# A change to a kernel

A Trainium2 kernel in raw Bass. Each change is traced through the code before it is run; then its result is given, and at the end why.

## The inputs

The reference program's inputs, by name, type and shape:

~~~text
x: float32 [4, 512, 512]
ctx_2048: float32 [4, 512, 512]
mask_BxS2_bk0: bool [4, 512]
L0_attn_in_proj_w: float32 [2320, 512]
L0_attn_out_proj_w: float32 [512, 1024]
L0_attn_D: float32 [16]
L0_attn_dt_bias: float32 [16]
L0_attn_A_log: float32 [16]
L0_attn_bnorm_w: float32 [128]
L0_attn_cnorm_w: float32 [128]
L0_attn_ln_w: float32 [512]
L0_attn_ln_b: float32 [512]
L0_ffn_W_r: float32 [512, 1]
L0_ffn_b_r: float32 [1]
L0_ffn_W1: float32 [512, 2048]
L0_ffn_b1: float32 [2048]
L0_ffn_W2: float32 [2048, 512]
L0_ffn_b2: float32 [512]
L0_ffn_position_ids: int32 [4, 1024]
L0_ffn_cache_position: int32 [1024]
L1_attn_weight_qkv: float32 [768, 512]
L1_attn_weight_proj: float32 [512, 512]
L1_ffn_w1: float32 [1408, 512]
L1_ffn_w2: float32 [512, 1408]
L1_ffn_w3: float32 [1408, 512]
~~~

## The kernel

This version passes the check below. Parts that the changes do not touch are left out, as marked.

~~~python
from contextlib import ExitStack
import numpy as np
import concourse.bass as bass
from concourse import mybir
F32 = mybir.dt.float32
F32R = mybir.dt.float32r
BF16 = mybir.dt.bfloat16
U32 = mybir.dt.uint32
U8 = mybir.dt.uint8
ALU = mybir.AluOpType
ACT = mybir.ActivationFunctionType
AX = mybir.AxisListType
# ... lines 13 to 15 left out
P = 128
BATCH, SEQ, D = 4, 512, 512
NT = BATCH * SEQ // P
TPB = SEQ // P
KD = D // P
EPS = 1e-5
DI, DS, NH, HD = 1024, 128, 16, 64
DPROJ = 2 * DI + 2 * DS + NH
HG = 4
NG = NH // HG
SLOTS = 128
# ... lines 27 to 29 left out
AH, AKV, AHD = 16, 4, 32
# ... lines 31 to 41 left out
        self.engine, self.sig, self.seen = engine, sig, {}
    def wait_ge(self, name, count):
        if self.seen.get(name, 0) < count:
            self.engine.wait_ge(self.sig(name), count)
            self.seen[name] = count
# ... lines 47 to 52 left out
class Banks:
    def __init__(self, banks):
        self.banks, self.turn, self.n, self.of, self.let_go = banks, list(range(len(banks))), 0, {}, {}
    def claim(self, w, key, name, count):
        at = self.turn[self.n % len(self.turn)]
        self.n += 1
        if at in self.let_go:
            w.wait_ge(*self.let_go[at])
        self.let_go[at] = (name, count)
        self.of[key] = self.banks[at]
        return self.banks[at]
    def use(self, turn):
        self.turn, self.n = turn, 0
class Region:
    def __init__(self, nc, start, end):
        self.nc, self.at, self.end = nc, start, end
    def room(self, shape, dt):
        size = SIZE[dt]
        for extent in shape[1:]:
            size *= extent
        return -(-size // 32) * 32
    def one(self, name, shape, dt=F32):
        at, self.at = self.at, self.at + self.room(shape, dt)
        assert self.at <= self.end, (name, self.at, self.end)
        return self.nc.alloc_sbuf_tensor_at(name, list(shape), dt, offset=at)
    def ring(self, name, count, shape, dt=F32):
        return [self.one(f"{name}_{n}", shape, dt) for n in range(count)]
def decoder_kernel(nc, x_in, ctx_in, ctxT_in, mask_in, win_in, wout_in, d_in, dtb_in, alog_in, bw_in, cw_in,
                   lnw_in, lnb_in, wr_in, br_in, w1_in, b1_in, w2_in, b2_in, wqkv_in, wproj_in,
                   f1_in, f2_in, f3_in, out):
    with ExitStack() as top:
        signals = {}
        def sig(name):
            if name not in signals:
                signals[name] = top.enter_context(nc.semaphore(name))
            return signals[name]
        banks = Banks([top.enter_context(nc.psum_tensor(f"bank{i}", [P, 512], F32)) for i in range(8)])
        top_end = nc.sbuf_usable_end // 32 * 32
# ... lines 91 to 93 left out
        mhalf = fixed.one("mhalf", [P, 8])
        ph = Region(nc, fixed.at, top_end)
        win_hi, win_lo = (ph.one(n, [P, KD, DPROJ], F32R) for n in ("win_hi", "win_lo"))
        win_end = ph.at
        wout_hi, wout_lo = (ph.one(n, [P, DI // P, D], F32R) for n in ("wout_hi", "wout_lo"))
        lnw, lnb = ph.one("lnw", [P, KD]), ph.one("lnb", [P, KD])
        bw, cw, bcw = (ph.one(n, [P, 1]) for n in ("bw", "cw", "bcw"))
        dvec, dtb, nega = (ph.one(n, [P, NH]) for n in ("dvec", "dtb", "nega"))
# ... lines 102 to 104 left out
        a_mv = ph.ring("a_mv", 2, [P, TPB, 2])
        a_rs = ph.ring("a_rs", 2, [P, 6, TPB])
        un = ph.one("un", [P, D])
# ... lines 108 to 110 left out
        dt = ph.ring("dt", 2, [P, 4, NH])
        dth = ph.ring("dth", 2, [P, NH], F32R)
# ... lines 113 to 134 stand in the diff
            return ap.rearrange("p (h d) -> p h d", d=HD)
        def order_of(m):
            b, c = divmod(m, TPB)
            return 3 * b + c - 1, 3 * b + c
        rt = Region(nc, fixed.at, top_end)
        gathered_hi, gathered_lo = (rt.one(n, [P, KD, BATCH * SLOTS], F32R) for n in ("gathered_hi", "gathered_lo"))
        place_start = rt.at
        place = rt.ring("place", BATCH, [P, SEQ])
# ... lines 143 to 157 left out
        ph = Region(nc, rt.at, qtmp_start)
# ... lines 159 to 162 left out
        before = ph.one("before", [P, P])
        count = ph.one("count", [P, SLOTS])
# ... lines 165 to 173 left out
        wrow, spare = ph.one("wrow", [P, SEQ]), ph.one("spare", [P, SEQ])
# ... lines 175 to 178 left out
        ph = Region(nc, fin.at, qtmp_start)
# ... lines 180 to 206 left out
        at = spread("at", 1, [P, 3, BATCH * AH])[0]
# ... lines 208 to 248 left out
        def tensor_program(e):
# ... lines 250 to 260 left out
            def turn_un(i):
                bank = banks.claim(w, ("un", i), "uT_hi", i + 1)
                w.wait_ge("consts", 2)
                w.wait_ge("u_ready", i + 1)
                turn(bank, un, KD, ident).then_inc(sig("u_turned"), 1)
            def project(i, n):
                a, b = cuts[n]
                let_go = [("bc_scaled", i + 1), ("xs_ready", 2 * i + 1), ("xs_ready", 2 * i + 2),
                          ("z_ready", 2 * i + 1), ("z_ready", 2 * i + 2)][n]
                bank = banks.claim(w, ("proj", i, n), *let_go)
                w.wait_ge("win_lo", n + 1)
                w.wait_ge("uT_lo", i + 1)
                hi, lo = a_uT_hi[i % 2], a_uT_lo[i % 2]
                product(bank[:, 0:b - a], [pair for k in range(KD) for pair in thrice(
                    hi[:, k, :], lo[:, k, :], win_hi[:, k, a:b], win_lo[:, k, a:b])]).then_inc(sig("projected"), 1)
            def turn_bc(m):
                bank = banks.claim(w, ("bcT", m), "bcT_ready", m + 1)
                w.wait_ge("bc_scaled", m + 1)
                turn(bank, bc[m % 2], 2, ident).then_inc(sig("bc_turned"), 1)
# ... lines 280 to 286 stand in the diff
                e.matmul(bank[:, 2 * NH:3 * NH], ones[:], da, start=True, stop=True).then_inc(sig("sums_done"), 1)
            def pair(m):
                bank = banks.claim(w, ("pair", m), "cb_ready", m + 1)
                w.wait_ge("bcT_ready", m + 1)
                e.matmul(bank[:, 0:P], cb[:], cT[:], start=True, stop=True).then_inc(sig("pair_done"), 1)
# ... lines 292 to 298 stand in the diff
                    n = (2 * G + k) % 4
                    made = product(bank[:, k * 2 * P:(k + 1) * 2 * P],
                                   [(beyond_r[:], half[n][:].rearrange("p a b -> p (a b)")) for half in (da_hi, da_lo)])
# ... lines 302 to 311 left out
            def y_product(m, n):
                bank = banks.claim(w, ("y", m, n), "y_added", 2 * m + n + 1)
                w.wait_ge("xs_ready", 2 * m + 2)
                for j in range(NH // 2):
                    h = n * NH // 2 + j
                    w.wait_ge("w_ready", NG * m + h // HG + 1)
# ... lines 318 to 320 left out
            def state_product(m):
                if m % TPB == TPB - 1:
                    return
                _, si = order_of(m)
                for n in range(2):
                    bank = banks.claim(w, ("state", m, n), "state_ready", 2 * si + n + 1)
                    w.wait_ge("xs_weighted", si + 1)
                    e.matmul(bank[:], bc[m % 2][:, 0:DS], xs[m % 2][:, n * 512:(n + 1) * 512],
                             start=True, stop=True).then_inc(sig("state_done"), 1)
# ... lines 330 to 333 left out
            def mix_out(k):
                bank = banks.claim(w, ("out", k), "x_mixed", k + 1)
                w.wait_ge("win_lo", NP)
                w.wait_ge("yT_lo", 2 * k + 2)
                product(bank[:], [pair for c in range(DI // P) for pair in thrice(
# ... lines 339 to 347 stand in the diff
                    turn_bc(m)
                    sums(m)
                    decay(m, 0)
                if i + 1 < NT:
                    turn_un(i + 1)
# ... lines 353 to 358 stand in the diff
                if new:
                    project(i, 1)
                    project(i, 2)
                if mix:
# ... lines 363 to 370 left out
                if mix:
                    decay(m, 3)
                if new:
                    project(i, 4)
                if mix:
                    off_product(m, 1)
# ... lines 377 to 384 stand in the diff
                turn(bank, b_u[i % 2], KD, ident).then_inc(sig("u_turned"), 1)
            def scores(i):
                b = i // TPB
                bank = banks.claim(w, ("scores", i), "masked", i + 1)
# ... lines 389 to 397 left out
            def recall(i):
                b = i // TPB
                bank = banks.claim(w, ("read", i), "x_recalled", i + 1)
                w.wait_ge("pT_ready", i + 1)
                w.wait_ge(f"ctx_loaded_{b % 2}", 16 * (b // 2 + 1))
                t = pT[i % 2]
# ... lines 404 to 410 stand in the diff
                                       ident[:])
                made.then_inc(sig("route_turn"), 1)
            def positions(b):
                bank = banks.claim(w, ("pos", b), "route_step", 10 * b + 6)
# ... lines 415 to 419 left out
            def gather(b):
                bank = banks.claim(w, ("rows", b), "gathered_lo", b + 1)
                w.wait_ge("picked", b + 1)
                for k in range(KD):
                    made = product(bank[:, k * P:(k + 1) * P],
# ... lines 425 to 431 stand in the diff
                    turn_p(i - 2)
# ... lines 433 to 444 left out
            accs = [banks.claim(w, ("acc", b), "blk_ready", b + 1) for b in range(BATCH)]
# ... lines 446 to 452 stand in the diff
                for k in range(KD):
                    cols = slice(k * P, (k + 1) * P)
                    pairs += thrice(hi[:, cols], lo[:, cols], gathered_hi[:, k, :], gathered_lo[:, k, :])
# ... lines 456 to 513 left out
            def turn_bf16(key, src, n, ready, let_go, turned):
                for part, a in enumerate(range(0, n, 8)):
# ... lines 516 to 518 left out
                    half = bank[:].bitcast(BF16)
# ... lines 520 to 541 left out
            for n in range(NT + 5):
# ... lines 543 to 565 left out
                if n < NT:
# ... lines 567 to 584 stand in the diff
                                ALU.subtract, ALU.mult).then_inc(sig("u_ready"), 1)
            def low_uT(i):
                w.wait_ge("uT_hi", i + 1)
                e.tensor_tensor(a_uT_lo[i % 2][:].rearrange("p k n -> p (k n)"), un[:],
                                a_uT_hi[i % 2][:].bitcast(F32).rearrange("p k n -> p (k n)"),
                                ALU.subtract).then_inc(sig("uT_lo"), 1)
            def low_piece(n):
                w.wait_ge("win_hi", n + 1)
                hi, lo, _, _ = todo[n]
                e.tensor_tensor(lo, piece_view(n), hi.bitcast(F32), ALU.subtract).then_inc(sig("win_lo"), 1)
            def dt_raw(i):
# ... lines 596 to 603 stand in the diff
            def scale_bc(i):
                bank = banks.of["proj", i, 0]
                w.wait_ge("bc_rms", 2 * i + 2)
                for n in range(2):
# ... lines 608 to 625 stand in the diff
                if m % TPB:
# ... lines 627 to 630 left out
                w.wait_ge("mixer_consts", 2)
                e.tensor_scalar(cT[:], bank[:, P:2 * P], bcw[:], None, ALU.mult).then_inc(sig("bcT_ready"), 1)
            def mask_pair(m):
                w.wait_ge("consts", 6)
                w.wait_ge("pair_done", m + 1)
# ... lines 636 to 642 stand in the diff
                    h = q * HG + k * HG // 2
                    made = e.tensor_tensor(
                        da_hi[(2 * G + k) % 4][:], upto[:].unsqueeze(1).broadcast_to([P, HG // 2, P]),
                        dth[m % 2][:, h:h + HG // 2].bitcast(F32).unsqueeze(2).broadcast_to([P, HG // 2, P]),
                        ALU.mult)
                made.then_inc(sig("da_hi"), 1)
# ... lines 649 to 654 left out
            def scale_off(m, n):
# ... lines 656 to 658 left out
                half = NH // 2
# ... lines 660 to 678 left out
            def gate_z(i, n):
                part = zs[i % 2][:, n * 512:(n + 1) * 512]
                w.wait_ge("z_tanh", 2 * i + n + 1)
                e.scalar_tensor_tensor(out=part, in0=part, scalar=1.0, in1=banks.of["proj", i, 3 + n][:],
                                       op0=ALU.add, op1=ALU.mult).then_inc(sig("z_ready"), 1)
# ... lines 684 to 692 left out
            def add_state(m):
                b, c = divmod(m, TPB)
                if c == TPB - 1:
                    return
                _, si = order_of(m)
                for n in range(2):
                    bank, part = banks.of["state", m, n], state[:, n * 512:(n + 1) * 512]
                    w.wait_ge("state_done", 2 * si + n + 1)
                    if c:
                        w.wait_ge("state_decayed", 2 * b + c)
                        e.tensor_tensor(part, part, bank[:], ALU.add).then_inc(sig("state_ready"), 1)
                    else:
                        if b:
                            w.wait_ge("off_done", 6 * b)
                        e.tensor_copy(part, bank[:]).then_inc(sig("state_ready"), 1)
            def low_yT(k, n):
                cols = slice(n * 512, (n + 1) * 512)
                w.wait_ge("yT_hi", 2 * k + n + 1)
                e.tensor_tensor(yT_lo[:, cols], banks.of["yT", k, n][:], yT_hi[:, cols].bitcast(F32),
                                ALU.subtract).then_inc(sig("yT_lo"), 1)
            def add_mixed(k):
                w.wait_ge("x_scaled", k + 1)
                w.wait_ge("out_done", k + 1)
                e.scalar_tensor_tensor(out=x[k][:], in0=banks.of["out", k][:], scalar=0.5, in1=x[k][:],
# ... lines 717 to 749 stand in the diff
                    spread_hi(m, 2)
                    weigh_pair(m, 1)
                    spread_hi(m, 3)
                if old:
                    low_yT(k, 0)
                if mix:
# ... lines 756 to 788 stand in the diff
                    w.wait_ge(done, n)
                e.tensor_scalar(tmp.bitcast(U32), val.bitcast(U32), 0x7F800000, None, ALU.bitwise_and).then_inc(
                    sig("vector_step"), 1)
                w.wait_ge("vector_step", own.next())
                e.tensor_scalar(tmp, tmp, 2.0 ** -6, 1.5 * 2.0 ** 20, ALU.max, ALU.mult).then_inc(
                    sig("vector_step"), 1)
                w.wait_ge("vector_step", own.next())
                e.tensor_tensor(val, val, tmp, ALU.add).then_inc(sig("vector_step"), 1)
                w.wait_ge("vector_step", own.next())
                e.tensor_tensor(val, val, tmp, ALU.subtract).then_inc(sig(done), 1)
# ... lines 799 to 830 left out
                e.scalar_tensor_tensor(out=x[i][:], in0=banks.of["read", i][:], scalar=sm[i % 3][:, 5:6], in1=x[i][:],
                                       op0=ALU.mult, op1=ALU.add).then_inc(sig("x_recalled"), 1)
# ... lines 833 to 835 left out
            def weigh(i):
# ... lines 837 to 843 left out
                w.wait_ge("small_loaded", 176)
                w.wait_ge("vector_step", own.next())
                e.tensor_tensor_reduce(spare[:], u, wr[:], 1.0, 0.0, ALU.mult, ALU.add,
                                       r[:, 2, c:c + 1]).then_inc(sig("vector_step"), 1)
                dotted.append(own.next())
            def weights_done(b):
                wc = route[b][:, 2, :]
                w.wait_ge("vector_step", dotted[TPB * b + TPB - 1])
# ... lines 852 to 858 stand in the diff
                    made = e.tensor_scalar(spare[:], wrow[:], wc[:, c:c + 1], None, ALU.is_ge, ALU.add,
# ... lines 860 to 867 left out
                for c in range(1, TPB):
                    w.wait_ge("route_step", 10 * b + 1 + c)
                    e.tensor_tensor(acc[:, c:c + 1], acc[:, c - 1:c], sel[:, c - 1:c], ALU.add).then_inc(
                        sig("route_step"), 1)
            def pick_slots(b):
                r = route[b]
                mean, rstd, sel, acc, pos = (r[:, n, :] for n in (0, 1, 4, 5, 6))
# ... lines 875 to 878 left out
                e.tensor_scalar(pos, pos, -1.0, None, ALU.add).then_inc(sig("route_step"), 1)
# ... lines 880 to 886 left out
                e.tensor_scalar(acc, sel, -1.0, 1.0, ALU.mult, ALU.add).then_inc(sig("route_step"), 1)
# ... lines 888 to 890 left out
                e.scalar_tensor_tensor(out=mean, in0=mean, scalar=-1.0, in1=rstd, op0=ALU.mult,
                                       op1=ALU.mult).then_inc(sig("route_step"), 1)
                w.wait_ge("route_step", 10 * b + 10)
# ... lines 894 to 900 stand in the diff
                flat = wq[:, b].rearrange("p k n -> p (k n)")
# ... lines 902 to 970 left out
            def ternary_done(n):
                w.wait_ge("vector_step", own.next())
                dst = (f1, f3, f2)[n][:].rearrange("p a b -> p (a b)")
# ... lines 974 to 1018 left out
            def attend_softmax(n):
                s = n % BATCH
                raw, low, expd = (at[:, k, 0:(s + 1) * AH] for k in range(3))
# ... lines 1022 to 1035 left out
            def attend_weights(n):
                s = n % BATCH
                raw, low, expd = (at[:, k, 0:(s + 1) * AH] for k in range(3))
# ... lines 1039 to 1179 left out
                    for k in range(4 * n + 4, 4 * n + 8):
                        add_routed(k)
# ... lines 1182 to 1192 stand in the diff
            def high_uT(i):
                bank = banks.of["un", i]
                w.wait_ge("small_loaded", 112)
                w.wait_ge("u_turned", i + 1)
                if i >= 2:
                    w.wait_ge("projected", 5 * (i - 1))
                for k in range(KD):
                    for dst in (a_uT_hi[i % 2][:, k, :], un[:, k * P:(k + 1) * P]):
                        made = e.activation(dst, bank[:, k * P:(k + 1) * P], ACT.Identity, bias=lnb[:, k:k + 1],
                                            scale=lnw[:, k:k + 1])
                made.then_inc(sig("uT_hi"), 1)
            def square_bc(i):
                bank = banks.of["proj", i, 0]
                w.wait_ge("projected", 5 * i + 1)
                if i >= 2:
                    w.wait_ge("bc_scaled", i - 1)
                    w.wait_ge("bc_turned", i - 1)
                    w.wait_ge("state_done", 2 * state_count(i - 2))
                for n in range(2):
                    made = e.activation(bc[i % 2][:, n * DS:(n + 1) * DS], bank[:, n * DS:(n + 1) * DS], ACT.Square,
                                        accum_out=sq[i % 2][:, n:n + 1])
# ... lines 1214 to 1220 stand in the diff
                w.wait_ge("dt_log", 3 * i + 2)
                e.activation(lg, lg, ACT.Ln, bias=1.0).then_inc(sig("dt_log"), 1)
            def keep_xs(i, n):
                w.wait_ge("projected", 5 * i + 2 + n)
                if i >= 2:
                    w.wait_ge("y_done", 2 * (i - 2) + 2)
                    w.wait_ge("y_skip", i - 1)
                    w.wait_ge("state_done", 2 * state_count(i - 2))
                e.activation(xs[i % 2][:, n * 512:(n + 1) * 512], banks.of["proj", i, 1 + n][:], ACT.Copy).then_inc(
                    sig("xs_ready"), 1)
            def tanh_z(i, n):
                w.wait_ge("projected", 5 * i + 4 + n)
                if i >= 2:
                    w.wait_ge("y_gated", 2 * (i - 2) + 2)
                e.activation(zs[i % 2][:, n * 512:(n + 1) * 512], banks.of["proj", i, 3 + n][:], ACT.Tanh,
                             scale=0.5).then_inc(sig("z_tanh"), 1)
            def exp_sums(m):
                w.wait_ge("sums_done", m + 1)
                if m >= 2:
                    w.wait_ge("state_decayed", decay_count(m - 2))
                    w.wait_ge("off_scaled", 2 * off_count(m - 2))
                    w.wait_ge("xs_weighted", state_count(m - 2))
                e.activation(ex[m % 2][:].rearrange("p a h -> p (a h)"), banks.of["sums", m][:, 0:3 * NH],
                             ACT.Exp).then_inc(sig("ex_ready"), 1)
            def exp_decay(m, q):
                G = NG * m + q
# ... lines 1247 to 1295 stand in the diff
                    exp_decay(m, 2)
                if new:
                    tanh_z(i, 0)
                if mix:
                    exp_decay(m, 3)
# ... lines 1301 to 1304 left out
            def keep_uT(i):
# ... lines 1306 to 1308 left out
                e.activation(b_uT[i % 2][:], banks.of["u", i][:], ACT.Copy).then_inc(sig("uT_hi"), 1)
# ... lines 1310 to 1314 left out
            def keep_pT(i):
# ... lines 1316 to 1318 left out
                e.activation(pT[i % 2][:], banks.of["p", i][:], ACT.Copy).then_inc(sig("pT_ready"), 1)
            def keep_row(b):
# ... lines 1321 to 1335 stand in the diff
                    keep_pT(i - 2)
# ... lines 1337 to 1352 left out
            def high_half(m, f):
# ... lines 1354 to 1356 left out
                e.activation(half_hi[m][f % 2][:], wchunk[m][f % WCHUNKS][:], ACT.Copy).then_inc(
                    sig(f"half_hi_{m}"), 1)
            def gelu(f):
                w.wait_ge("small_loaded", 176)
# ... lines 1361 to 1367 left out
                e.activation(hT_hi[f % 2][:], c_h[f % 2][:], ACT.Copy).then_inc(sig("hT_hi"), 1)
            def keep_x(i):
                b, c = divmod(i, TPB)
                w.wait_ge("kept_ready", b + 1)
# ... lines 1372 to 1378 stand in the diff
            high_half(1, 0)
# ... lines 1380 to 1391 left out
            e.activation(wqkv_hi[:], wqkv[:], ACT.Copy).then_inc(sig("wqkv_hi"), 1)
# ... lines 1393 to 1405 left out
            def exp_keys(n):
                low, expd = (at[:, k, 0:(n % BATCH + 1) * AH] for k in (1, 2))
# ... lines 1408 to 1455 left out
        def gpsimd_program(e):
            w = Waits(e, sig)
            def diagonal(ap, start, op, pattern, slope, fill, name, n):
                e.memset(ap, start).then_inc(sig(name), 1)
# ... lines 1460 to 1470 stand in the diff
                e.tensor_scalar(r1, var, EPS, 1.0, ALU.add, ALU.mult).then_inc(sig("stat_step"), 1)
                w.wait_ge("stat_step", n + 1)
                e.tensor_tensor(r1, r1, half, ALU.pow).then_inc(sig("stat_step"), 1)
                w.wait_ge("stat_step", n + 2)
                e.tensor_tensor(tmp, r1, r1, ALU.mult).then_inc(sig("stat_step"), 1)
                w.wait_ge("stat_step", n + 3)
                e.tensor_tensor(tmp, tmp, var, ALU.mult).then_inc(sig("stat_step"), 1)
                w.wait_ge("stat_step", n + 4)
                e.tensor_scalar(r2, tmp, EPS, 1.0, ALU.add, ALU.mult).then_inc(sig("stat_step"), 1)
                w.wait_ge("stat_step", n + 5)
                e.tensor_tensor(r2, r2, half, ALU.pow).then_inc(sig("stat_step"), 1)
                w.wait_ge("stat_step", n + 6)
                e.tensor_tensor(rr, r1, r2, ALU.mult).then_inc(sig("stat_step"), 1)
                e.tensor_scalar(gain, r1, 1.0, 1.0, ALU.add, ALU.mult).then_inc(sig("stat_step"), 1)
                e.tensor_tensor(shift, mean, r1, ALU.mult).then_inc(sig("stat_step"), 1)
                w.wait_ge("stat_step", n + 9)
                e.tensor_scalar(shift, shift, -1.0, 1.0, ALU.mult, ALU.mult).then_inc(sig("stat_step"), 1)
            def root_bc(i):
                s = sq[i % 2]
                w.wait_ge("bc_squared", i + 1)
# ... lines 1491 to 1499 stand in the diff
                    h = q * HG + k * HG // 2
                    made = e.tensor_tensor(
                        da_lo[(2 * G + k) % 4][:], upto[:].unsqueeze(1).broadcast_to([P, HG // 2, P]),
                        dt[m % 2][:, 3, h:h + HG // 2].unsqueeze(2).broadcast_to([P, HG // 2, P]), ALU.mult)
                made.then_inc(sig("da_lo"), 1)
            def skip_y(m):
                w.wait_ge("xs_ready", 2 * m + 2)
# ... lines 1507 to 1513 stand in the diff
                if m % TPB == 0:
# ... lines 1515 to 1519 left out
                e.tensor_tensor(y[m % 2][:, cols], y[m % 2][:, cols], off[:], ALU.add).then_inc(sig("y_off"), 1)
# ... lines 1521 to 1530 left out
            e.memset(mhalf[:], -0.5).then_inc(sig("consts"), 1)
            diagonal(upto[:], 1.0, ALU.is_ge, 1, -1, 0.0, "consts", 4)
# ... lines 1533 to 1541 stand in the diff
                if new:
# ... lines 1543 to 1556 stand in the diff
                e.tensor_scalar(mv[:, 2:3], mv[:, 1:2], EPS, 1.0, ALU.add, ALU.mult).then_inc(sig(name), 1)
                w.wait_ge(name, 2 * n + 1)
                e.tensor_tensor(mv[:, 2:3], mv[:, 2:3], mhalf[:, 0:1], ALU.pow).then_inc(sig(name), 1)
            def hide_masked(b):
# ... lines 1561 to 1563 left out
                e.tensor_scalar(hide[b % 2][:], mk[b % 2][:], -1.0, 1e30, ALU.add, ALU.mult).then_inc(
# ... lines 1565 to 1684 left out
                    attend_last(a)
# ... lines 1686 to 1697 stand in the diff
                else:
# ... lines 1699 to 1703 left out
                e.dma_start(mk[b % 2][:], mask_in[b:b + 1, :].broadcast_to([P, SEQ])).then_inc(
# ... lines 1705 to 1708 left out
            def load_chunk(f):
                for m, src in enumerate((w1_in, w2_in)):
                    if f >= WCHUNKS:
                        w.wait_ge(f"half_lo_{m}", f - WCHUNKS + 1)
                    e.dma_start(wchunk[m][f % WCHUNKS][:], src[:, f, :]).then_inc(
                        sig(f"wchunk{m}_{f % WCHUNKS}"), 16)
            def load_stage(n):
# ... lines 1716 to 1734 stand in the diff
            e.dma_start(wr[:], wr_in.broadcast_to([P, D])).then_inc(sig("small_loaded"), 16)
            e.dma_start(br[:], br_in.broadcast_to([P, 1])).then_inc(sig("small_loaded"), 16)
            load_memory(1)
            e.dma_start(b1[:], b1_in).then_inc(sig("small_loaded"), 16)
            e.dma_start(b2[:], b2_in.broadcast_to([P, D])).then_inc(sig("small_loaded"), 16)
# ... lines 1740 to 1765 left out
def kernel(**inputs):
# ... lines 1767 to 1803 left out
    for n, a in laid.items():
        a = np.ascontiguousarray(a)
        arrays[n + "_in"] = a
        args.append(nc.dram_tensor(n + "_in", a.shape, mybir.dt.from_np(a.dtype), kind="ExternalInput").ap())
# ... lines 1808 to 1811 left out
~~~

## The check

Each version is built for the chip and then run in the instruction-level simulator with its race detector on. The run must end, and the outputs must be finite and agree with the reference within bounds. A version can fail by a data race, a semaphore race, a deadlock, NaN or inf, wrong values, a read of memory that it has not written, or a refusal by the build. The simulator fills memory that was never written with NaN and refuses most reads of bytes that still belong to an earlier tile. The race detector takes semaphore waits and drains, with what follows from them, as order. Queue order serves between TensorE's matmuls and transposes, except in the row-tile case below; on another engine it does not order a compute instruction's write after an earlier compute instruction's read, whatever the distance. It also counts as data races, when nothing orders them, two engines on one PSUM bank and 32-partition quadrant, reads included; two matmuls from different row tiles of one tiling mode into one bank and quadrant; and two Pool instructions in which different Q7 cores both read or both write the same 16 partitions, the cores being counted from each operand's start partition. A wait on an engine's compute instruction covers its earlier compute instructions. Most reads of SBUF or PSUM bytes last written under another tensor's name are refused, padding included.

## Change 1, to the kernel above

~~~diff
--- before.py
+++ after.py
@@ -113,22 +113,29 @@
         cb, cT = ph.one("cb", [P, P]), ph.one("cT", [P, P])
         xs, zs = ph.ring("xs", 2, [P, DI]), ph.ring("zs", 2, [P, DI])
         ex = ph.ring("ex", 2, [P, 3, NH])
+        land_at = [ph.at]
         da_hi, da_lo = (ph.ring(n, 4, [P, HG // 2, P], F32R) for n in ("da_hi", "da_lo"))
-        pieces_at = [ph.at]
+        land_at.append(ph.at)
         wgt = ph.ring("wgt", NG, [P, HG, P])
-        pieces_at.append(ph.at)
+        land_at.append(ph.at)
         y = ph.ring("y", 2, [P, DI])
+        land_at.append(ph.at)
+        yT_hi, yT_lo = ph.one("yT_hi", [P, DI], F32R), ph.one("yT_lo", [P, DI], F32R)
         off = ph.one("off", [P, 512])
-        yT_hi, yT_lo = ph.one("yT_hi", [P, DI], F32R), ph.one("yT_lo", [P, DI], F32R)
         state = ph.one("state", [P, DI])
-        piece = [Region(nc, at, top_end).one(f"piece_{n}", [P, KD * 512]) for n, at in enumerate(pieces_at)]
+        land = [Region(nc, at, top_end).one(f"land_{n}", [P, KD * 512]) for n, at in enumerate(land_at)]
         cuts = [(2 * DI, DPROJ), (DI, DI + 512), (DI + 512, 2 * DI), (0, 512), (512, DI)]
         todo = [(win_hi[:, :, a:b], win_lo[:, :, a:b], win_in[:, :, a:b], b - a) for a, b in cuts]
         todo += [(wout_hi[:, a:a + KD, :], wout_lo[:, a:a + KD, :], wout_in[:, a:a + KD, :], D)
                  for a in range(0, DI // P, KD)]
         NP = len(todo)
+        lands = [0, 1, 2, 3, 0, 2, 3]
+        rounds = [lands[:n].count(lands[n]) for n in range(NP)]
+        groups = [(0, 0, 1), (0, 1, TPB)] + [(b, 0, TPB) for b in range(1, BATCH)]
+        def group_of(i):
+            return min(i, 1) if i < TPB else i // TPB + 1
         def piece_view(n):
-            return piece[n % 2][:, 0:KD * todo[n][3]].rearrange("p (k n) -> p k n", k=KD)
+            return land[lands[n]][:, 0:KD * todo[n][3]].rearrange("p (k n) -> p k n", k=KD)
         def heads(ap, a, b):
             return ap[:, a:b].unsqueeze(2).broadcast_to([P, b - a, HD])
         def by_head(ap):
@@ -280,7 +287,7 @@
             def sums(m):
                 bank = banks.claim(w, ("sums", m), "ex_ready", m + 1)
                 w.wait_ge("consts", 8)
-                w.wait_ge("dt_step", 5 * m + 5)
+                w.wait_ge("dt_step", 6 * m + 6)
                 da = dt[m % 2][:, 2, :]
                 e.matmul(bank[:, 0:NH], upto[:], da, start=True, stop=True)
                 e.matmul(bank[:, NH:2 * NH], beyond[:], da, start=True, stop=True)
@@ -292,7 +299,7 @@
             def decay(m, q):
                 G = NG * m + q
                 bank = banks.claim(w, ("decay", G), "decay_exp", G + 1)
-                w.wait_ge("mixer_consts", 3)
+                w.wait_ge("mixer_consts", 1)
                 w.wait_ge("da_hi", G + 1)
                 w.wait_ge("da_lo", G + 1)
                 for k in range(2):
@@ -339,9 +346,15 @@
                     yT_hi[:, c * P:(c + 1) * P], yT_lo[:, c * P:(c + 1) * P], wout_hi[:, c, :],
                     wout_lo[:, c, :])]).then_inc(sig("out_done"), 1)
             turn_un(0)
-            for i in range(NT + 2):
+            project(0, 0)
+            project(0, 1)
+            project(0, 2)
+            turn_un(1)
+            project(0, 3)
+            project(0, 4)
+            for i in range(1, NT + 2):
                 m, k = i - 1, i - 2
-                new, mix, old = i < NT, 0 <= m < NT, 0 <= k
+                new, mix, old = i < NT, m < NT, 0 <= k
                 if new:
                     project(i, 0)
                 if mix:
@@ -353,6 +366,7 @@
                 if mix:
                     pair(m)
                 if old:
+                    state_product(m - 1)
                     turn_y(k, 0)
                 if mix:
                     decay(m, 1)
@@ -377,8 +391,6 @@
                     y_product(m, 1)
                 if old:
                     mix_out(k)
-                if mix:
-                    state_product(m)
             def turn_u(i):
                 bank = banks.claim(w, ("u", i), "uT_hi", NT + i + 1)
                 w.wait_ge("u_ready", NT + i + 1)
@@ -404,7 +416,7 @@
                 product(bank[:], [(t[:, k * P:(k + 1) * P], ctx[b % 2][:, k, :]) for k in range(TPB)]).then_inc(
                     sig("recalled"), 1)
             def spread_weights(b):
-                bank = banks.claim(w, ("row", b), "row_ready", b + 1)
+                bank = banks.claim(w, ("row", b), "route_kept", 3 * b + 1)
                 w.wait_ge("weighed", b + 1)
                 for c in range(TPB):
                     made = e.transpose(bank[:, c * P:(c + 1) * P], route[b][:, 2, c:c + 1].broadcast_to([P, P]),
@@ -425,7 +437,7 @@
                                    [(u3[b % 2][:, c, k * P:(k + 1) * P], pick[:, c, :]) for c in range(TPB)])
                 made.then_inc(sig("route_turn"), 1)
             def turn_pick(b):
-                bank = banks.claim(w, ("place", b), "placed", b + 1)
+                bank = banks.claim(w, ("place", b), "route_kept", 3 * b + 3)
                 turn(bank, pick[:].rearrange("p c s -> p (c s)"), TPB, ident).then_inc(sig("route_turn"), 1)
             for i in range(NT + 2):
                 if 2 <= i:
@@ -446,7 +458,7 @@
             banks.use([(banks.n + k) % 8 for k in range(8 - BATCH)])
             def ffn_up(f):
                 bank = banks.claim(w, ("up", f), "gelu", f + 1)
-                w.wait_ge("placed", BATCH)
+                w.wait_ge("route_kept", 3 * BATCH)
                 w.wait_ge("half_lo_0", f + 1)
                 hi, lo = half_hi[0][f % 2], half_lo[0][f % 2]
                 pairs = []
@@ -567,18 +579,22 @@
                     qkv_product(n)
         def vector_program(e):
             w, own = Waits(e, sig), Steps()
-            def a_stats(b):
-                w.wait_ge(f"x_loaded_{b}", 64)
-                for c in range(TPB):
+            def a_stats(g):
+                b, first, end = groups[g]
+                if g:
+                    w.wait_ge(f"x_loaded_{b}", 64 - 16 * first)
+                else:
+                    w.wait_ge("x_first", 16)
+                for c in range(first, end):
                     made = e.bn_stats(a_st[:, c, :], x[b * TPB + c][:])
                 made.then_inc(sig("vector_step"), 1)
                 w.wait_ge("vector_step", own.next())
-                for c in range(TPB):
+                for c in range(first, end):
                     made = e.bn_aggr(a_mv[b % 2][:, c, :], a_st[:, c, :])
                 made.then_inc(sig("a_moments"), 1)
             def normal(i):
                 b, c = divmod(i, TPB)
-                w.wait_ge("stat_step", 10 * b + 10)
+                w.wait_ge("stat_step", 10 * group_of(i) + 10)
                 if i:
                     w.wait_ge("uT_lo", i)
                 e.tensor_scalar(un[:], x[i][:], a_mv[b % 2][:, c, 0:1], a_rs[b % 2][:, 2, c:c + 1],
@@ -596,8 +612,11 @@
                 bank = banks.of["proj", i, 0]
                 w.wait_ge("small_loaded", 112)
                 w.wait_ge("bc_squared", i + 1)
+                if i:
+                    w.wait_ge("dt_step", 6 * i)
                 if i >= 2:
                     w.wait_ge("sums_done", i - 1)
+                    w.wait_ge("da_hi", NG * (i - 1))
                     w.wait_ge("da_lo", NG * (i - 1))
                 e.tensor_tensor(dt[i % 2][:, 0, :], bank[:, 2 * DS:2 * DS + NH], dtb[:], ALU.add).then_inc(
                     sig("dt_step"), 1)
@@ -608,18 +627,6 @@
                     made = e.tensor_scalar(bc[i % 2][:, n * DS:(n + 1) * DS], bank[:, n * DS:(n + 1) * DS],
                                            sq[i % 2][:, 2 + n:3 + n], None, ALU.mult)
                 made.then_inc(sig("bc_scaled"), 1)
-            def dt_rest(i):
-                raw, lg, da, low = (dt[i % 2][:, n, :] for n in range(4))
-                w.wait_ge("dt_log", 3 * i + 3)
-                e.scalar_tensor_tensor(out=da, in0=raw, scalar=0.0, in1=lg, op0=ALU.max, op1=ALU.add).then_inc(
-                    sig("dt_step"), 1)
-                w.wait_ge("mixer_consts", 1)
-                w.wait_ge("dt_step", 5 * i + 2)
-                e.tensor_tensor(da, da, nega[:], ALU.mult).then_inc(sig("dt_step"), 1)
-                w.wait_ge("dt_step", 5 * i + 3)
-                e.tensor_copy(dth[i % 2][:], da).then_inc(sig("dt_step"), 1)
-                w.wait_ge("dt_step", 5 * i + 4)
-                e.tensor_tensor(low, da, dth[i % 2][:].bitcast(F32), ALU.subtract).then_inc(sig("dt_step"), 1)
             def turned_bc(m):
                 bank = banks.of["bcT", m]
                 w.wait_ge("bc_turned", m + 1)
@@ -636,7 +643,7 @@
                 e.tensor_tensor(cb[:], banks.of["pair", m][:, 0:P], upto[:], ALU.mult).then_inc(sig("cb_ready"), 1)
             def spread_hi(m, q):
                 G = NG * m + q
-                w.wait_ge("dt_step", 5 * m + 5)
+                w.wait_ge("dt_step", 6 * m + 6)
                 if G >= 2:
                     w.wait_ge("decay_summed", G - 1)
                 for k in range(2):
@@ -717,33 +724,42 @@
                                        op0=ALU.mult, op1=ALU.add).then_inc(sig("x_mixed"), 1)
             a_stats(0)
             normal(0)
-            w.wait_ge("nega_exp", 1)
-            e.tensor_scalar(nega[:], nega[:], -1.0, None, ALU.mult).then_inc(sig("mixer_consts"), 1)
-            e.tensor_tensor(bcw[:], bw[:], cw[:], ALU.mult).then_inc(sig("mixer_consts"), 1)
+            low_piece(0)
+            low_uT(0)
+            low_piece(1)
+            a_stats(1)
+            low_piece(2)
             w.wait_ge("consts", 8)
             e.tensor_copy(beyond_r[:], beyond[:]).then_inc(sig("mixer_consts"), 1)
-            low_piece(0)
-            low_uT(0)
-            for i in range(NT + 2):
+            w.wait_ge("small_loaded", 112)
+            e.tensor_tensor(bcw[:], bw[:], cw[:], ALU.mult).then_inc(sig("mixer_consts"), 1)
+            normal(1)
+            dt_raw(0)
+            scale_bc(0)
+            low_piece(3)
+            low_piece(4)
+            low_uT(1)
+            gate_z(0, 0)
+            gate_z(0, 1)
+            low_piece(5)
+            for i in range(1, NT + 2):
                 m, k = i - 1, i - 2
-                new, mix, old = i < NT, 0 <= m < NT, 0 <= k
+                new, mix, old = i < NT, m < NT, 0 <= k
                 if i + 1 < NT:
                     normal(i + 1)
-                if i == 0:
-                    low_piece(1)
                 if mix:
                     spread_hi(m, 0)
                     turned_bc(m)
+                if old:
+                    add_state(m - 1)
                 if new:
                     dt_raw(i)
                 if mix:
                     spread_hi(m, 1)
                 if new:
                     scale_bc(i)
-                    dt_rest(i)
-                if i == 0:
-                    low_piece(2)
-                    low_piece(3)
+                if i == 1:
+                    low_piece(6)
                 if mix:
                     mask_pair(m)
                     weigh_pair(m, 0)
@@ -756,33 +772,25 @@
                     scale_off(m, 0)
                 if i + 1 < NT:
                     low_uT(i + 1)
-                if i == 0:
-                    low_piece(4)
                 if mix:
                     weigh_pair(m, 2)
                     gate_y(m, 0)
                 if new:
                     gate_z(i, 0)
-                if i == 0:
-                    low_piece(5)
                 if mix:
                     weigh_pair(m, 3)
                 if old:
                     low_yT(k, 1)
                 if new:
                     gate_z(i, 1)
-                if i == 0:
-                    low_piece(6)
                 if mix:
                     scale_off(m, 1)
                     gate_y(m, 1)
                     decay_state(m)
-                if i + 2 < NT and (i + 2) % TPB == 0:
-                    a_stats((i + 2) // TPB)
+                if i + 3 < NT and (i + 3) % TPB == 0:
+                    a_stats((i + 3) // TPB + 1)
                 if old:
                     add_mixed(k)
-                if mix:
-                    add_state(m)
             dotted = []
             def to_fp8(val, tmp, done, n):
                 if n:
@@ -852,7 +860,7 @@
                 e.tensor_scalar(wc, wc, br[:], None, ALU.add).then_inc(sig("weighed"), 1)
             def select(b):
                 wc, cnt, sel, acc = (route[b][:, n, :] for n in range(2, 6))
-                w.wait_ge("row_ready", b + 1)
+                w.wait_ge("route_kept", 3 * b + 1)
                 w.wait_ge("weighed", b + 1)
                 w.wait_ge("vector_step", dotted[-1])
                 for c in range(TPB):
@@ -894,7 +902,7 @@
                 e.tensor_scalar(rstd, rstd, 1.0, None, ALU.add).then_inc(sig("kept_ready"), 1)
             def low_gathered(b):
                 slots = slice(b * SLOTS, (b + 1) * SLOTS)
-                w.wait_ge("gathered_hi", b + 1)
+                w.wait_ge("route_kept", 3 * b + 2)
                 e.tensor_tensor(gathered_lo[:, :, slots], banks.of["rows", b][:].rearrange("p (k s) -> p k s", k=KD),
                                 gathered_hi[:, :, slots].bitcast(F32), ALU.subtract).then_inc(sig("gathered_lo"), 1)
             def memory_limits(b):
@@ -1182,11 +1190,11 @@
         def scalar_program(e):
             w = Waits(e, sig)
             def high_piece(n):
-                w.wait_ge(f"piece_{n % 2}", 16 * (n // 2 + 1))
+                w.wait_ge(f"land_{lands[n]}", 16 * (rounds[n] + 1))
                 e.activation(todo[n][0], piece_view(n), ACT.Copy).then_inc(sig("win_hi"), 1)
             def scale_x(i):
                 b, c = divmod(i, TPB)
-                w.wait_ge("stat_step", 10 * b + 10)
+                w.wait_ge("stat_step", 10 * group_of(i) + 10)
                 w.wait_ge("u_ready", i + 1)
                 e.activation(x[i][:], x[i][:], ACT.Identity, bias=a_rs[b % 2][:, 4, c:c + 1],
                              scale=a_rs[b % 2][:, 3, c:c + 1]).then_inc(sig("x_scaled"), 1)
@@ -1214,7 +1222,7 @@
                 made.then_inc(sig("bc_squared"), 1)
             def log_dt(i):
                 raw, lg = dt[i % 2][:, 0, :], dt[i % 2][:, 1, :]
-                w.wait_ge("dt_step", 5 * i + 1)
+                w.wait_ge("dt_step", 6 * i + 1)
                 e.activation(lg, raw, ACT.Abs).then_inc(sig("dt_log"), 1)
                 w.wait_ge("dt_log", 3 * i + 1)
                 e.activation(lg, lg, ACT.Exp, scale=-1.0).then_inc(sig("dt_log"), 1)
@@ -1247,49 +1255,57 @@
                 if m:
                     w.wait_ge("y_done", 2 * (m - 1) + q // 2 + 1)
                 else:
-                    w.wait_ge("win_lo", NP)
+                    w.wait_ge("win_lo", 2)
                 w.wait_ge("decay_summed", G + 1)
                 e.activation(wgt[q][:].rearrange("p a b -> p (a b)"), banks.of["decay", G][:], ACT.Exp).then_inc(
                     sig("decay_exp"), 1)
             def high_yT(k, n):
                 w.wait_ge("y_turned", 2 * k + n + 1)
-                w.wait_ge("out_done", k)
+                if k:
+                    w.wait_ge("out_done", k)
+                else:
+                    w.wait_ge("win_lo", NP)
                 e.activation(yT_hi[:, n * 512:(n + 1) * 512], banks.of["yT", k, n][:], ACT.Copy).then_inc(
                     sig("yT_hi"), 1)
-            w.wait_ge("small_loaded", 112)
-            e.activation(nega[:], nega[:], ACT.Exp).then_inc(sig("nega_exp"), 1)
             high_piece(0)
-            scale_x(0)
             high_uT(0)
             high_piece(1)
-            for i in range(NT + 2):
+            high_piece(2)
+            square_bc(0)
+            e.activation(nega[:], nega[:], ACT.Exp).then_inc(sig("nega_exp"), 1)
+            log_dt(0)
+            high_piece(3)
+            keep_xs(0, 0)
+            high_piece(4)
+            high_uT(1)
+            scale_x(0)
+            scale_x(1)
+            keep_xs(0, 1)
+            tanh_z(0, 0)
+            tanh_z(0, 1)
+            high_piece(5)
+            for i in range(1, NT + 2):
                 m, k = i - 1, i - 2
-                new, mix, old = i < NT, 0 <= m < NT, 0 <= k
+                new, mix, old = i < NT, m < NT, 0 <= k
+                if mix:
+                    exp_sums(m)
                 if i + 1 < NT:
                     scale_x(i + 1)
+                if mix:
+                    exp_decay(m, 0)
                 if new:
                     square_bc(i)
-                if mix:
-                    exp_sums(m)
-                if i == 0:
-                    high_piece(2)
-                    high_piece(3)
+                if i == 1:
+                    high_piece(6)
                 if new:
                     log_dt(i)
-                if mix:
-                    exp_decay(m, 0)
                 if i + 1 < NT:
                     high_uT(i + 1)
-                if i == 0:
-                    high_piece(4)
                 if mix:
                     exp_decay(m, 1)
                 if new:
                     keep_xs(i, 0)
                     keep_xs(i, 1)
-                if i == 0:
-                    high_piece(5)
-                    high_piece(6)
                 if old:
                     high_yT(k, 0)
                 if mix:
@@ -1321,15 +1337,15 @@
                 w.wait_ge("route_turn", 4 * b + 1)
                 if b:
                     w.wait_ge("route_step", 10 * (b - 1) + 1)
-                e.activation(wrow[:], banks.of["row", b][:], ACT.Copy).then_inc(sig("row_ready"), 1)
+                e.activation(wrow[:], banks.of["row", b][:], ACT.Copy).then_inc(sig("route_kept"), 1)
             def high_gathered(b):
                 w.wait_ge("route_turn", 4 * b + 3)
                 e.activation(gathered_hi[:, :, b * SLOTS:(b + 1) * SLOTS],
                              banks.of["rows", b][:].rearrange("p (k s) -> p k s", k=KD), ACT.Copy).then_inc(
-                    sig("gathered_hi"), 1)
+                    sig("route_kept"), 1)
             def keep_place(b):
                 w.wait_ge("route_turn", 4 * b + 4)
-                e.activation(place[b][:], banks.of["place", b][:], ACT.Copy).then_inc(sig("placed"), 1)
+                e.activation(place[b][:], banks.of["place", b][:], ACT.Copy).then_inc(sig("route_kept"), 1)
             w.wait_ge("x_mixed", NT)
             for i in range(NT + 2):
                 if 2 <= i:
@@ -1372,7 +1388,7 @@
                 e.activation(x[i][:], x[i][:], ACT.Identity, bias=route[b][:, 0, c:c + 1],
                              scale=route[b][:, 1, c:c + 1]).then_inc(sig("x_kept"), 1)
             w.wait_ge("gathered_lo", BATCH)
-            w.wait_ge("placed", BATCH)
+            w.wait_ge("route_kept", 3 * BATCH)
             high_half(0, 0)
             high_half(0, 1)
             gelu(0)
@@ -1460,11 +1476,12 @@
                 w.wait_ge(name, n + 1)
                 e.affine_select(out=ap, in_=ap, compare_op=op, fill=fill, base=0, pattern=[[pattern, P]],
                                 channel_multiplier=slope).then_inc(sig(name), 1)
-            def stats(b):
-                r1, r2, rr, gain, shift, tmp = (a_rs[b % 2][:, n, :] for n in range(6))
-                mean, var = a_mv[b % 2][:, :, 0], a_mv[b % 2][:, :, 1]
-                half, n = mhalf[:, 0:TPB], 10 * b
-                w.wait_ge("a_moments", b + 1)
+            def stats(g):
+                b, first, end = groups[g]
+                r1, r2, rr, gain, shift, tmp = (a_rs[b % 2][:, n, first:end] for n in range(6))
+                mean, var = a_mv[b % 2][:, first:end, 0], a_mv[b % 2][:, first:end, 1]
+                half, n = mhalf[:, 0:end - first], 10 * g
+                w.wait_ge("a_moments", g + 1)
                 if b >= 2:
                     w.wait_ge("u_ready", TPB * (b - 1))
                     w.wait_ge("x_scaled", TPB * (b - 1))
@@ -1491,9 +1508,26 @@
                 e.tensor_scalar(s[:, 0:2], s[:, 0:2], 1.0 / DS, EPS, ALU.mult, ALU.add).then_inc(sig("bc_rms"), 1)
                 w.wait_ge("bc_rms", 2 * i + 1)
                 e.tensor_tensor(s[:, 2:4], s[:, 0:2], mhalf[:, 0:2], ALU.pow).then_inc(sig("bc_rms"), 1)
+            def decay_logs(i):
+                raw, lg, da, low = (dt[i % 2][:, n, :] for n in range(4))
+                w.wait_ge("dt_log", 3 * i + 3)
+                if i >= 2:
+                    w.wait_ge("sums_done", i - 1)
+                    w.wait_ge("da_hi", NG * (i - 1))
+                e.tensor_scalar(da, raw, 0.0, -1.0, ALU.max, ALU.mult).then_inc(sig("dt_step"), 1)
+                w.wait_ge("dt_step", 6 * i + 2)
+                e.tensor_tensor(da, da, lg, ALU.subtract).then_inc(sig("dt_step"), 1)
+                w.wait_ge("nega_exp", 1)
+                w.wait_ge("dt_step", 6 * i + 3)
+                e.tensor_tensor(da, da, nega[:], ALU.mult).then_inc(sig("dt_step"), 1)
+                w.wait_ge("dt_step", 6 * i + 4)
+                e.tensor_copy(dth[i % 2][:], da).then_inc(sig("dt_step"), 1)
+                w.wait_ge("dt_step", 6 * i + 5)
+                e.tensor_tensor(low, da, dth[i % 2][:].bitcast(F32), ALU.subtract).then_inc(sig("dt_step"), 1)
             def spread_lo(m, q):
                 G = NG * m + q
-                w.wait_ge("dt_step", 5 * m + 5)
+                w.wait_ge("win_lo", 5)
+                w.wait_ge("dt_step", 6 * m + 6)
                 if G >= 2:
                     w.wait_ge("decay_summed", G - 1)
                 for k in range(2):
@@ -1507,7 +1541,7 @@
                 if m >= 2:
                     w.wait_ge("y_turned", 2 * (m - 2) + 2)
                 else:
-                    w.wait_ge("win_lo", NP)
+                    w.wait_ge("win_lo", 6)
                 e.tensor_tensor(by_head(y[m % 2][:]), by_head(xs[m % 2][:]), heads(dvec, 0, NH), ALU.mult).then_inc(
                     sig("y_skip"), 1)
             def add_off(m, n):
@@ -1533,9 +1567,12 @@
             diagonal(beyond[:], 1.0, ALU.is_gt, -1, 1, 0.0, "consts", 6)
             w.wait_ge("consts", 8)
             stats(0)
-            for i in range(NT + 2):
+            stats(1)
+            root_bc(0)
+            decay_logs(0)
+            for i in range(1, NT + 2):
                 m = i - 1
-                new, mix = i < NT, 0 <= m < NT
+                new, mix = i < NT, m < NT
                 if mix:
                     spread_lo(m, 0)
                     spread_lo(m, 1)
@@ -1543,14 +1580,15 @@
                     root_bc(i)
                 if mix:
                     spread_lo(m, 2)
+                    spread_lo(m, 3)
                     skip_y(m)
-                    spread_lo(m, 3)
+                if new:
+                    decay_logs(i)
+                if i + 2 < NT and (i + 2) % TPB == 0:
+                    stats((i + 2) // TPB + 1)
+                if mix:
                     add_off(m, 0)
-                if mix:
                     add_off(m, 1)
-                if i + 2 < NT and (i + 2) % TPB == 0:
-                    stats((i + 2) // TPB)
-                if mix:
                     weigh_xs(m)
             def rstd(mv, moments, name, n):
                 w.wait_ge(moments, n + 1)
@@ -1686,12 +1724,12 @@
         def sync_program(e):
             w = Waits(e, sig)
             def load_x(b):
-                for i in range(b * TPB, (b + 1) * TPB):
+                for i in range(max(1, b * TPB), (b + 1) * TPB):
                     e.dma_start(x[i][:], x_in[i]).then_inc(sig(f"x_loaded_{b}"), 16)
             def load_piece(n):
-                if n >= 2:
-                    w.wait_ge("win_lo", n - 1)
-                e.dma_start(piece_view(n), todo[n][2]).then_inc(sig(f"piece_{n % 2}"), 16)
+                if rounds[n]:
+                    w.wait_ge("win_lo", lands[:n].index(lands[n]) + 1)
+                e.dma_start(piece_view(n), todo[n][2]).then_inc(sig(f"land_{lands[n]}"), 16)
             def load_memory(b):
                 if b < in_win:
                     w.wait_ge("projected", len(cuts) * NT)
@@ -1716,19 +1754,24 @@
                 if n:
                     w.wait_ge("ternary", n)
                 else:
-                    w.wait_ge("placed", BATCH)
+                    w.wait_ge("route_kept", 3 * BATCH)
                 e.dma_start(stage[:], (f1_in, f3_in, f2_in)[n]).then_inc(sig("stage_loaded"), 16)
+            e.dma_start(x[0][:], x_in[0]).then_inc(sig("x_first"), 16)
+            load_piece(0)
+            for dst, src in ((lnw, lnw_in), (lnb, lnb_in)):
+                e.dma_start(dst[:], src).then_inc(sig("small_loaded"), 16)
+            load_piece(1)
+            for dst, src in ((dtb, dtb_in), (nega, alog_in), (dvec, d_in)):
+                e.dma_start(dst[:], src.broadcast_to([P, NH])).then_inc(sig("small_loaded"), 16)
+            for dst, src in ((bw, bw_in), (cw, cw_in)):
+                e.dma_start(dst[:], src).then_inc(sig("small_loaded"), 16)
             load_x(0)
-            for dst, src in ((lnw, lnw_in), (lnb, lnb_in), (bw, bw_in), (cw, cw_in)):
-                e.dma_start(dst[:], src).then_inc(sig("small_loaded"), 16)
-            for dst, src in ((dvec, d_in), (dtb, dtb_in), (nega, alog_in)):
-                e.dma_start(dst[:], src.broadcast_to([P, NH])).then_inc(sig("small_loaded"), 16)
-            load_piece(0)
-            load_piece(1)
             load_piece(2)
+            load_piece(3)
+            load_piece(4)
+            load_piece(5)
+            load_piece(6)
             load_x(1)
-            for n in range(3, NP):
-                load_piece(n)
             load_x(2)
             load_x(3)
             load_memory(0)
~~~

### Trace

1. The diff in order.
 - Layout: `land_0..3` overlay da_hi/da_lo, wgt, y and yT_hi/yT_lo. `off` moves behind yT. `lands`, `rounds`, `groups`, `group_of` are new.
 - Tensor: dt_step counts become 6 per chunk, mixer_consts 1. A prologue holds chunk 0's projections. `state_product(m - 1)` follows `pair(m)`. Bank releases use `route_kept`.
 - Vector: stats by group, new prologue, `dt_rest` gone, `add_state(m - 1)` early. `nega` is no longer negated.
 - Scalar: new prologue, changed loop order, wgt and yT gates on win_lo, three semaphores merged into `route_kept`.
 - Pool: grouped `stats`, `decay_logs` added, gates win_lo 5 and 6, reordering.
 - Sync: `x_first`, piece loads through `land_*`, `load_x(0)` without tile 0.

2. Overlay sizes. A land is KD*512*4 = 8192 bytes. da_hi is 4*2*128*4 = 4096 and da_lo the same, so land_0 fits exactly. wgt is 4*2048 = 8192, y is 2*4096, yT_hi plus yT_lo is 8192. No land reaches a neighbour, and no tensor grew.

3. Reuse of lands. `lands` is 0,1,2,3,0,2,3, so rounds are 0,0,0,0,1,1,1. Piece 4 waits win_lo 1, piece 5 waits 3, piece 6 waits 4; each is the low pass of that land's earlier piece, which itself waited win_hi. `high_piece` waits 16 or 32 on its own land semaphore. The second DMA is ordered after the first was consumed, so no count is shared in flight.

4. Does da_hi overwrite land_0 while `low_piece(4)` still reads it? `spread_hi(0,0)` waits only dt_step 6, and Vector queue order is no cover for a write after a read. Between them Vector runs `gate_z(0,1)`, waiting z_tanh 2. That comes from `tanh_z(0,1)` on projected 5, from `project(0,4)`, which waits `win_lo` n+1 = 5. The chain orders it. da_lo on Pool waits `win_lo` 5 directly.

5. Other overlays: wgt at m=0 waits win_lo 2, covering piece 1. y at m=0,1 waits win_lo 6, covering pieces 2 and 5. `high_yT(0,n)` waits win_lo NP = 7, covering 3 and 6; `low_yT` follows yT_hi.

6. dt_step now has two incrementing engines. `dt_raw(i)` waits 6i for i>0 and makes 6i+1. `log_dt` waits that, and `decay_logs` waits dt_log 3i+3, then makes five increments with waits 6i+2 to 6i+5. Can two increments race for one value? Each is ordered after all earlier ones, so counts are unique: chunk 0 ends at 6, chunk 1 at 12, chunk 15 at 96.

7. dt buffers, i=2, slot 0. Raw and lg were last read by `decay_logs(0)`, complete by dt_step 12. da was read by `sums(0)`: sums_done 1. dth was read by `spread_hi(0,*)`: da_hi 4. Low was read by Pool's own `spread_lo(0,*)`; `dt_raw(2)` waits da_lo 4, and dt_log carries that to Pool. The value is -(max(raw,0)) - lg, times exp(alog), equal to the former product. All operands are SBUF, legal for Pool. The Trainium skill does not say how Pool rounds an F32R copy; `da_lo` is already an F32R output from Pool in the kernel.

8. nega and constants. The exp of nega runs after `high_uT(0)` with its small_loaded 112, so its DMA has landed; Pool waits nega_exp 1. beyond_r is mixer_consts 1, matching `decay`; bcw is 2, matching `turned_bc`. bcw's inputs have their own 112 wait. The seven small DMAs total 112.

9. Groups. x_loaded_0 gets 48 from three DMAs, and group 1 waits 64-16 = 48; x[0] has x_first. `stats` makes ten increments, so normal(0) waits 10, normal(1..3) 20, normal(4) 30. Columns 0 and 1..3 of a_st and a_rs are disjoint. At i=1 Vector does a_stats(2) for batch 1; Pool does stats(2) at i=2; normal(4) is at i=3. The last are a_stats(4) at i=9 and stats(4) at i=10. Reuse of a_rs[0] by batch 2 waits u_ready 4 and x_scaled 4.

10. Prologue progress. Vector reaches dt_raw(0) after normal(1), needing pieces 0 to 2 and stat_step 20. Scalar's log_dt(0) precedes high_piece(3), whose low pass follows scale_bc(0). Pool's root_bc(0) follows stats(1). Tensor's project(0,3) needs win_lo 4, which follows. Scalar's high_piece(4) precedes high_uT(1), and Vector uses the same order. tanh_z precedes high_piece(5), and gate_z precedes low_piece(5). No cycle appears.

11. Does the delayed state product lock up? At i=2, square_bc(2) waits state_done 2 from state_product(0), now in Tensor's iteration 2. Before it Tensor needs project(2,0), turn_bc(1), sums(1), decay(1,0), turn_un(3), pair(1). Scalar's exp_sums(1) and exp_decay(1,0) come before square_bc(2). Vector's normal(3), spread_hi(1,0), turned_bc(1) precede add_state(0). Pool's spread_lo(1,0) precedes root_bc(2), and weigh_xs(0) ended iteration 1. None needs square_bc(2). That `state_count` is inclusive is defined in left-out lines; its uses agree with it.

12. Bank turns there. With eight banks, the two state claims follow six claims of the iteration, so they meet prior-iteration banks, released by that iteration's z, y or x_mixed work. At i=1 the prologue used banks 0-6; project(1,0) takes 7 and turn_bc(0) takes 0 on uT_hi 1. Middle lines of the Tensor loop are left out.

13. State order. decay_state(m) still precedes add_state(m), now across an iteration. keep_xs and square_bc wait state_done before reusing xs and bc. At i=16 the product is for m-1=14; at i=17 it is 15, c=3, and both functions return.

14. route_kept. Scalar alone increments it; row, gathered, place wait for route_turn 4b+1, 4b+3, 4b+4 and are counted on as 3b+1, 3b+2, 3b+3. The calls' exact placement, which sets that order, is left out.

15. Pool's reorder: spread_lo(m,3) needs decay_summed 4m+2, that is decay(m,1), which does not need skip_y(m). decay_logs(i) needs log_dt(i), free of add_off(m,*). No wait is turned round.

16. The riskiest new access is spread_hi(0,0) over land_0 after low_piece(4); `w.wait_ge("z_tanh", 2 * i + n + 1)` in gate_z closes it. The forecast is a pass, with residual risk in unseen loop lines and bank turns.

Verdict before the run: it passes the check (chance of passing: 82 in 100).

### Result

The version passed the check. It also gave the right result on a Trainium2 chip.

## Why change 1 passed

A near version read memory that it had not written, or went out of bounds:

~~~text
RuntimeError: Attempt to read data for sbuf tensor land_0_127 (id: 84) accessed memory that's potentially conflicting with
  - da_lo_0_113 (line 77, 
~~~

From that version to this one:

~~~diff
--- before.py
+++ after.py
@@ -1527,4 +1527,5 @@
             def spread_lo(m, q):
                 G = NG * m + q
+                w.wait_ge("win_lo", 5)
                 w.wait_ge("dt_step", 6 * m + 6)
                 if G >= 2:
~~~

The place most easily broken is the new overlay of `land_0` on `da_hi` and `da_lo`, which before the change shared bytes with no load piece. `lands` puts pieces 0 and 4 there, and piece 4 fills all 8192 bytes, so it covers `da_lo`, the last 4096.

Pool reaches `spread_lo(0, 0)` right after `decay_logs(0)`. It needs dt_step 6, and for G = 0 and 1 there is no `decay_summed` wait. dt_step 6 needs only `log_dt(0)` and the exp behind `nega_exp`, both of which Scalar issues before `high_piece(3)` and `high_piece(4)`. So dt_step says nothing about piece 4. `w.wait_ge("win_lo", 5)` does: the fifth `win_lo` is `low_piece(4)`, which itself waited for the fifth `win_hi`.

The near version lacks exactly that line, and its message reports a read of `land_0` meeting `da_lo_0`, the first tile written for G = 0, k = 0. Piece 0 is excluded, since `bc_squared` already follows `project(0, 0)` and win_lo 1. The reader is thus piece 4's high or low pass; the message does not say which (likely `high_piece(4)`).

`da_hi` needs no such line: Vector's `gate_z(0, 1)` waits on a tanh that follows `project(0, 4)`, which waits win_lo 5. The rule is the check's: most reads of SBUF or PSUM bytes last written under another tensor's name are refused. The near version on a chip: not run.

The trace in hindsight. Step 4 decided it: it asked whether the decay tiles overwrite `land_0` under piece 4, followed the `z_tanh` chain for `da_hi`, and named the direct "`win_lo` 5" wait for `da_lo`, the line the near version lacks. Step 16 ranked the `da_hi` write as riskiest; the run shows the one-line `da_lo` gate as the deciding place, and that was already closed.



Steps 11, 12 and 14 rested partly on left-out lines: `state_count`, the middle of the Tensor loop, the call order of the routing. The pass, in the simulator and separately on the chip, settles the doubts for this version, including step 7's Pool copy into F32R, where only the right result is shown, not the rounding.

To carry over. When staging buffers are laid over working tiles, check for each tile's first writer, on its own engine, that a wait covers the last read of the last piece staged there; a gate on the writer's input data, such as dt_step here, need not cover it.
